# A change to a kernel

A Trainium2 kernel in Tile for eight cores. Each change is traced through the code before it is run; then its result is given, and at the end why.

## The inputs

From the reference program:

~~~python
kernel_name = 'mk_cond_seq_d2_seqx_r2_52c14e'
~~~

The reference program's inputs, by name, type and shape, before any split over the cores:

~~~text
x: bfloat16 [8, 512, 512]
cond_1024: bfloat16 [8, 512]
L0_cond_g1: bfloat16 [512]
L0_cond_w_ada1: bfloat16 [1024, 512]
L0_cond_b_ada1: bfloat16 [1024]
L0_cond_w_qkv: bfloat16 [1536, 512]
L0_cond_b_qkv: bfloat16 [1536]
L0_cond_w_proj: bfloat16 [512, 512]
L0_cond_b_proj: bfloat16 [512]
L0_cond_g2: bfloat16 [512]
L0_cond_w_ada2: bfloat16 [1024, 512]
L0_cond_b_ada2: bfloat16 [1024]
L0_cond_w_fc1: bfloat16 [2048, 512]
L0_cond_b_fc1: bfloat16 [2048]
L0_cond_w_fc2: bfloat16 [512, 2048]
L0_cond_b_fc2: bfloat16 [512]
L1_cond_norm1_w: bfloat16 [512]
L1_cond_film1_w: bfloat16 [512, 1024]
L1_cond_film1_b: bfloat16 [1024]
L1_cond_q_w: bfloat16 [512, 512]
L1_cond_q_b: bfloat16 [512]
L1_cond_k_w: bfloat16 [512, 512]
L1_cond_k_b: bfloat16 [512]
L1_cond_v_w: bfloat16 [512, 512]
L1_cond_v_b: bfloat16 [512]
L1_cond_proj_w: bfloat16 [512, 512]
L1_cond_proj_b: bfloat16 [512]
L1_cond_norm2_w: bfloat16 [512]
L1_cond_film2_w: bfloat16 [512, 1024]
L1_cond_film2_b: bfloat16 [1024]
L1_cond_mlp_w1: bfloat16 [512, 2048]
L1_cond_mlp_b1: bfloat16 [2048]
L1_cond_mlp_w2: bfloat16 [2048, 512]
L1_cond_mlp_b2: bfloat16 [512]
~~~

## The kernel

This version passes the check below. Parts that the changes do not touch are left out, as marked.

~~~python
from contextlib import ExitStack
from concourse import mybir
import concourse.bass as bass
from concourse.libnrt import PhysicalAddress, get_dma_mask_from_physical, logical_to_physical_core_id
from concourse.kernels.custom_comms.operand import DstId, remote_transfer
AF = mybir.ActivationFunctionType
ALU = mybir.AluOpType
AX = mybir.AxisListType
BF = mybir.dt.bfloat16
F16 = mybir.dt.float16
F32 = mybir.dt.float32
I16 = mybir.dt.int16
ALL8 = ("core_a", "core_b", "hbm")
AB = ("core_a", "core_b")
GROUPS = [list(range(8))]
def input_shard_spec():
    return {
        "x": (ALL8, None, None),
        "L0_cond_w_ada1": (ALL8, None),
        "L0_cond_b_ada1": (ALL8,),
        "L0_cond_w_ada2": (ALL8, None),
        "L0_cond_b_ada2": (ALL8,),
# ... lines 23 to 36 left out
def kernel(tc, ins, outs):
    nc = tc.nc
    out = outs[0]
    V, S, G, T = nc.vector, nc.scalar, nc.gpsimd, nc.tensor
    ET = mybir.EngineType
    L0 = lambda n: ins["L0_cond_" + n]
    L1 = lambda n: ins["L1_cond_" + n]
    with ExitStack() as es:
        es.enter_context(tc.manual_schedule())
# ... lines 46 to 50 left out
        gp = es.enter_context(tc.psum_pool(name="gp", bufs=2))
# ... lines 52 to 58 left out
        def gps(dt=F32, n=512):
            return gp.tile([128, n], dt, name="g", tag="g")
        def load(eng, pool, shape, nm, ap):
            t = pool.tile(shape, BF, name=nm)
            eng.dma_start(out=t[:], in_=ap)
            return t
# ... lines 65 to 72 left out
        def brow(nm, ap):
            return load(nc.sync, cp, [128, 512], nm, ap.partition_broadcast(128))
        def after(dma, inst):
            tc.add_manual_dep(dma.ins, inst.ins.name,
                              mybir.DependencyInfo(mybir.DependencyClass.Sync, mybir.DependencyReason.DATA),
                              reason="keep bulk loads behind a small exchange")
        idb = cp.tile([128, 128], BF, name="idb")
        idf = cp.tile([128, 128], F32, name="idf")
        idh = cp.tile([128, 128], F16, name="idh")
        onf = cp.tile([128, 128], F32, name="onf")
        onbb = cp.tile([128, 128], BF, name="onbb")
# ... lines 84 to 91 left out
        cnt = cp.tile([1, 6], F32, name="cnt")
        for i, n in enumerate((1024 * 512, 1536 * 512, 1024 * 512, 512 * 512, 2048 * 512, 2048 * 512)):
            V.memset(cnt[:, i:i + 1], 1.0 / n)
        mhalf = cp.tile([128, 4], F32, name="mhalf")
        V.memset(mhalf[:], -0.5)
        m1536 = cp.tile([128, 1], F32, name="m1536")
        V.memset(m1536[:], -1536.0)
        p1536 = cp.tile([128, 1], F32, name="p1536")
        V.memset(p1536[:], 1536.0)
        selz = cp.tile([128, 4, 32], BF, name="selz")
# ... lines 102 to 104 left out
        bmask = cp.tile([128, 32], BF, name="bmask")
# ... lines 106 to 108 left out
        def rstd_of(ss, n):
            ms = sp.tile([128, 4], F32, name="ms", tag="ms")
            G.tensor_scalar(out=ms[:, :n], in0=ss, scalar1=1e-6, scalar2=None, op0=ALU.add)
            rs = sp.tile([128, 4], F32, name="rstd", tag="rstd")
            G.tensor_tensor(out=rs[:, :n], in0=ms[:, :n], in1=mhalf[:, :n], op=ALU.pow)
            return rs
        def transpose4(src, dst, eng, pool=None):
            ps = (pool or gps)(BF)
            for k in range(4):
                T.transpose(ps[:, 128 * k:128 * k + 128], src[:, 128 * k:128 * k + 128], idb[:])
            v = ps[:].rearrange("p (k c) -> p k c", c=128)
            if eng is S:
                S.activation(dst, v, AF.Copy)
            else:
                V.tensor_copy(dst, v)
        x1a = cp.tile([1, 8, 2], F32, name="x1a")
        x1b = cp.tile([1, 8, 4], F32, name="x1b")
        e1r = st.tile([1, 8, 128], BF, name="e1r")
        e2r = cp.tile([1, 8, 640], BF, name="e2r")
        w1_ = wp.tile([128, 8192], BF, name="w1", tag="w1")
        qkvT = w1_[:, 0:6144].rearrange("p (r f) -> p r f", r=8)
        projT = w1_[:, 6144:8192].rearrange("p (r f) -> p r f", r=8)
        fc1T = wp.tile([128, 8, 1024], BF, name="fc1T", tag="w2")
        fc2T = wp.tile([128, 8, 1024], BF, name="fc2T", tag="w3")
        aw = wp.tile([128, 8, 520], BF, name="aw")
        xdT = rp.tile([128, 4, 512], BF, name="xdT", tag="b")
        turn = [0]
        ring = [(ap_, "sc"), (op_, "po"), (ap_, "sc"), (op_, "pz")]
        def sps(dt=F32, n=512):
            turn[0] += 1
            pool, tag = ring[turn[0] % len(ring)]
            return pool.tile([128, n], dt, name="sps", tag=tag)
# ... lines 141 to 146 left out
        with ss_:
            def share(dst, src, i, acq, **kw):
                kw = kw or dict(repeat="R p f -> S p R f")
                inc = cc.remote_dma_broadcast_einops(dst, src, remote_sem=cc.sems[i], **kw)
                cc.wait_inc(cc.sems[i], inc, acquire=[acq])
            junk = st.tile([128, 1024], BF, name="junk")
            acc = st.tile([128, 2], F32, name="acc")
            accb = st.tile([128, 4], F32, name="accb")
            def sums(a, c0, n, dst, i):
                ps = sps()
                T.matmul(ps[0:1, 0:n], onf[:, 0:1], a[:, 0:n], start=True, stop=True)
                x = st.tile([1, 4], F32, name="x1s%d" % i)
                r = V.tensor_tensor(out=x[:, 0:n], in0=ps[0:1, 0:n], in1=cnt[:, c0:c0 + n], op=ALU.mult)
                share(dst[:], x[:, 0:n], i, dst[:])
                return r
            V.tensor_reduce(out=acc[:, 0:1], in_=wa1[:], axis=AX.X, op=ALU.add, apply_absolute_value=True)
            S.activation(junk[:, 0:768], wqkv[:], AF.Abs, accum_out=acc[:, 1:2])
            cm = st.tile([8, 4], F32, name="cm")
# ... lines 165 to 168 left out
            xt = rp.tile([128, 4, 512], BF, name="xt")
# ... lines 170 to 178 left out
            wpj = s2.tile([128, 4, 256], BF, name="wpj")
# ... lines 180 to 182 left out
            stg = cp.tile([56, 128], BF, name="stg")
# ... lines 184 to 197 left out
            cqh = st.tile([8, 512], F16, name="cqh")
            cq = st.tile([8, 512], BF, name="cq")
            V.tensor_scalar(out=cqh[:], in0=cc_[:], scalar1=cm[:, 2:3], scalar2=1536.0, op0=ALU.mult, op1=ALU.add)
            V.tensor_scalar(out=cq[:], in0=cqh[:], scalar1=1536.0, scalar2=cm[:, 1:2], op0=ALU.subtract, op1=ALU.mult)
            cT = s2.tile([128, 2, 4, 8], BF, name="cT")
# ... lines 203 to 212 left out
            def scales(xr, n, nm):
                ps = sps()
                T.matmul(ps[:, 0:8 * n], onf[0:1, :], xr[:].rearrange("p r f -> p (r f)"), start=True, stop=True)
                isw = cp.tile([128, n], F32, name="isw" + nm)
                sw = cp.tile([128, n], F32, name="sw" + nm)
                V.tensor_reduce(out=isw[:], in_=ps[:, 0:8 * n].rearrange("p (r f) -> p f r", r=8), axis=AX.X,
                                op=ALU.add)
                V.tensor_scalar(out=isw[:], in0=isw[:], scalar1=1e-5, scalar2=None, op0=ALU.max)
                V.reciprocal(sw[:], isw[:])
                return isw, sw
            def tern(w, sc, n, nm, pool=st):
                y = pool.tile([128, n], F16, name="y" + nm)
                V.tensor_scalar(out=y[:], in0=w[:], scalar1=sc, scalar2=1536.0, op0=ALU.mult, op1=ALU.add)
                V.tensor_scalar(out=y[:], in0=y[:], scalar1=1537.0, scalar2=1535.0, op0=ALU.min, op1=ALU.max)
                return y
            def tpost(y, nb):
                ps = sps(F16, 1024)
                for j in range(nb):
                    T.transpose(ps[:, 128 * j:128 * j + 128], y[:, 128 * j:128 * j + 128], idh[:])
                return ps
            def tpevac(ps, nb, dst, eng):
                v = ps[:, 0:128 * nb].rearrange("p (j c) -> p j c", c=128)
                if eng is V:
                    V.tensor_scalar(out=dst, in0=v, scalar1=1536.0, scalar2=None, op0=ALU.subtract)
                else:
                    S.activation(dst, v, AF.Identity, bias=m1536[:, 0:1])
            ssx = st.tile([128, 4], F32, name="ssx")
# ... lines 240 to 242 left out
            xn = rp.tile([128, 4, 512], BF, name="xn", tag="a")
# ... lines 244 to 246 left out
            a1T = st.tile([128, 4, 128], BF, name="a1T")
# ... lines 248 to 253 left out
            e1 = st.tile([8, 128], BF, name="e1")
# ... lines 255 to 257 left out
            qkvS = st.tile([128, 768], BF, name="qkvS")
# ... lines 259 to 265 left out
            def tpb(srcs, nm):
                ps = sps(BF, 1024)
                for j, s in enumerate(srcs):
                    T.transpose(ps[:, 128 * j:128 * j + 128], s, idb[:])
                r = s2.tile([128, 128 * len(srcs)], BF, name=nm)
                S.activation(r[:], ps[:, 0:128 * len(srcs)], AF.Copy)
                return r
            blk = lambda w, k: w[:, 128 * k:128 * k + 128]
            wqT = tpb([blk(wq, k) for k in range(4)], "wqT")
            wvT = tpb([blk(wv, k) for k in range(4)], "wvT")
# ... lines 276 to 279 left out
            vec = cp.tile([128, 56], F32, name="vec")
            vqb = cp.tile([128, 8], BF, name="vqb")
            projS = st.tile([128, 256], BF, name="projS")
# ... lines 283 to 286 left out
            vrep = s2.tile([128, 4, 8], BF, name="vrep")
            V.tensor_copy(vrep[:], vqb[:, 4:8].unsqueeze(2).to_broadcast([128, 4, 8]))
            pe2 = ap_.tile([128, 1024], F32, name="pe2", tag="sc")
            paw = ap_.tile([128, 1024], F32, name="paw", tag="sc")
# ... lines 291 to 294 left out
            def modrows(er, gb, nm, pool, eng):
                ps = pool()
                T.matmul(ps[:], onb[0:1, :], er[:, 0:4, 0:128], start=True, stop=True)
                a = cp.tile([128, 512], BF, name="modA" + nm)
# ... lines 299 to 301 left out
                b = cp.tile([128, 512], BF, name="modB" + nm)
# ... lines 303 to 308 left out
            xm = [wk_.tile([128, 512], BF, name="xm", tag="xm", bufs=4) for _ in range(4)]
            mq = [sp.tile([128, 3, 2], F32, name="mq", tag="mq") for _ in range(2)]
            ym = [None] * 4
            def mul_a(t, E=V):
                E.tensor_tensor(out=xm[t][:], in0=xn[:, t], in1=A1[:], op=ALU.mult)
            def add_b(t, E=V):
                E.tensor_tensor(out=xm[t][:], in0=xm[t][:], in1=B1[:], op=ALU.add)
# ... lines 316 to 327 left out
            a2T = s2.tile([128, 4, 128], BF, name="a2T")
# ... lines 329 to 338 left out
            e2 = s2.tile([8, 640], BF, name="e2")
            e2f = s2.tile([8, 640], F32, name="e2f")
            aws = s2.tile([128, 520], BF, name="aws")
# ... lines 342 to 352 left out
            def amax(t):
                V.tensor_reduce(out=mq[t // 2][:, 0, t % 2:t % 2 + 1], in_=xm[t][:], axis=AX.X, op=ALU.max,
                                apply_absolute_value=True)
            def step(p):
                V.tensor_scalar(out=mq[p][:, 1], in0=mq[p][:, 0], scalar1=1e-5, scalar2=1.0 / 127, op0=ALU.max,
                                op1=ALU.mult)
            def inv(p):
                V.reciprocal(mq[p][:, 2], mq[p][:, 1])
            def qy(t, E):
                ym[t] = wk_.tile([128, 512], F16, name="qy", tag="qy", bufs=3)
                s_ = mq[t // 2][:, 2, t % 2:t % 2 + 1]
                if E is S:
                    S.activation(ym[t][:], xm[t][:], AF.Identity, scale=s_, bias=p1536[:, 0:1])
                else:
                    V.tensor_scalar(out=ym[t][:], in0=xm[t][:], scalar1=s_, scalar2=1536.0, op0=ALU.mult, op1=ALU.add)
            xqs = [None] * 4
            def finq(t):
                xq = xqs[t] = wk_.tile([128, 512], BF, name="xq", tag="xq", bufs=3)
                V.tensor_scalar(out=xq[:], in0=ym[t][:], scalar1=1536.0, scalar2=mq[t // 2][:, 1, t % 2:t % 2 + 1],
                                op0=ALU.subtract, op1=ALU.mult)
            def fint(t, eng):
                transpose4(xqs[t][:], xdT[:, :, 128 * t:128 * t + 128], eng)
# ... lines 375 to 391 left out
            WQ = qkvT.rearrange("p (k h) c -> p k (h c)", h=2)
            WP = projT.rearrange("p (k h) c -> p k (h c)", h=2)
            qT = rp.tile([128, 4, 512], BF, name="qT", tag="c")
            kT = rp.tile([128, 4, 512], BF, name="kT", tag="d")
            vv = rp.tile([128, 4, 512], BF, name="vv", tag="e")
            isa = lambda i: iswa[:, i:i + 1]
            isb = lambda i: iswb[:, i:i + 1]
            def proj_q(g, hf):
                tk = slice(256 * hf, 256 * hf + 256)
                ps = gps(n=256)
                for k in range(4):
                    T.matmul(ps[:], WQ[:, k, 128 * g:128 * g + 128], xdT[:, k, tk], start=(k == 0), stop=(k == 3))
                V.tensor_scalar(out=qT[:, g, tk], in0=ps[:], scalar1=isa(1), scalar2=col("bqk", g), op0=ALU.mult,
                                op1=ALU.add)
            def proj_k(g, c=slice(0, 512)):
                ps = gps(n=c.stop - c.start)
                for k in range(4):
                    T.matmul(ps[:], WQ[:, k, 512 + 128 * g:640 + 128 * g], xdT[:, k, c], start=(k == 0), stop=(k == 3))
                V.tensor_scalar(out=kT[:, g, c], in0=ps[:], scalar1=isa(1), scalar2=col("bqk", 4 + g), op0=ALU.mult,
                                op1=ALU.add)
            def proj_v(t, ps):
                for k in range(4):
                    T.matmul(ps[:], xdT[:, k, 128 * t:128 * t + 128], WQ[:, k, 1024:1536], start=(k == 0),
                             stop=(k == 3))
            def evac_v(t, ps):
                V.scalar_tensor_tensor(out=vv[:, t], in0=ps[:], scalar=isa(1), in1=bvb[:], op0=ALU.mult, op1=ALU.add)
            col = lambda nm, i: vec[:, rows[nm] + i:rows[nm] + i + 1]
            vps = [op_.tile([128, 512], F32, name="vps", tag=tg) for tg in ("po", "pz")]
            proj_q(0, 0)
# ... lines 421 to 427 left out
        def values2(t):
            ps = vps[1] if t == 1 else gps()
            proj_v(t, ps)
            evac_v(t, ps)
        yf1 = [s2.tile([128, 1024], F16, name="yf1")]
        yf2 = s2.tile([128, 1024], F16, name="yf2")
        G.tensor_scalar(out=yf1[0][:], in0=wf1[:], scalar1=swb[:, 2:3], scalar2=1536.0, op0=ALU.mult, op1=ALU.add)
        G.tensor_scalar(out=yf1[0][:], in0=yf1[0][:], scalar1=1535.0, scalar2=1537.0, op0=ALU.max, op1=ALU.min)
        def tern_fc2():
            G.tensor_scalar(out=yf2[:], in0=wf2[:], scalar1=swb[:, 3:4], scalar2=1536.0, op0=ALU.mult, op1=ALU.add)
            G.tensor_scalar(out=yf2[:], in0=yf2[:], scalar1=1535.0, scalar2=1537.0, op0=ALU.max, op1=ALU.min)
        fc1S = s2.tile([128, 1024], BF, name="fc1S")
        def share_fc1():
            ps = gps(F16, 1024)
            for j in range(8):
                T.transpose(ps[:, 128 * j:128 * j + 128], yf1[0][:, 128 * j:128 * j + 128], idh[:])
            tpevac(ps, 8, fc1S[:].rearrange("p (c j) -> p j c", j=8), V)
            share(fc1T[:], fc1S[:], 6, fc1T[:])
        def share_fc2():
            fc2S = s2.tile([128, 2, 512], BF, name="fc2S")
            ps = gps(F16, 1024)
            for j in range(8):
                T.transpose(ps[:, 128 * j:128 * j + 128], yf2[:, 128 * j:128 * j + 128], idh[:])
            tpevac(ps, 8, fc2S[:].rearrange("p k (c j) -> p j k c", j=4), V)
            share(fc2T[:], fc2S[:].rearrange("p k f -> p (k f)"), 8, fc2T[:])
        e2b = cp.tile([128, 8, 128], BF, name="e2b")
        bvp = cp.tile([128, 512], BF, name="bvp")
        A2 = cp.tile([128, 512], BF, name="modA2")
        B2 = e2b[:, 4:8].rearrange("p r c -> p (r c)")
        ucol = cp.tile([128, 4], F32, name="ucol")
        fcol = [cp.tile([128, 8], F32, name="fcol%d" % i) for i in range(2)]
        e2d = nc.dram_tensor("e2d", [8, 640], BF, kind="Internal").ap()
# ... lines 460 to 479 left out
        def keep_warm(n):
            ps = gps()
            for _ in range(n):
                T.matmul(ps[:], idb[:], bvb[:], start=True, stop=True)
        oT = [rp.tile([128, 4, 256], BF, name="oT%d" % i, tag="f%d" % i) for i in range(2)]
        zs = [cp.tile([128, 256], BF, name="zs%d" % i) for i in range(2)]
        odT = rp.tile([128, 4, 512], BF, name="odT", tag="a")
        x1, x2, x3 = [None] * 4, [None] * 4, [None] * 4
        xdT2 = rp.tile([128, 4, 512], BF, name="xdT2", tag="b")
        SC0 = 32 ** -0.5
        def sumsq(xs, E=S):
            n = len(xs)
            ss = sp.tile([128, 2], F32, name="ss", tag="ss")
            for i, x in enumerate(xs):
                j = wk_.tile([128, 512], BF, name="sqj", tag="qj")
                if E is V:
                    V.scalar_tensor_tensor(out=j[:], in0=x[:], scalar=1.0 / 512, in1=x[:], op0=ALU.mult, op1=ALU.mult,
                                           accum_out=ss[:, i:i + 1])
                    continue
                S.activation(j[:], x[:], AF.Square, scale=512 ** -0.5, accum_out=ss[:, i:i + 1])
            return rstd_of(ss[:, 0:n], n)
        def quant2(xs, dsts, E=V):
            n = len(xs)
            m = sp.tile([128, 3, 2], F32, name="q2", tag="q2")
# ... lines 504 to 508 left out
            for i, x in enumerate(xs):
                y = wk_.tile([128, 512], F16, name="qy", tag="qy", bufs=3)
# ... lines 511 to 518 left out
        def attn_out(ts, pool, E=V):
            hf, n = ts[0] // 2, len(ts)
            tt = lambda t: slice(128 * t, 128 * t + 128)
            def t4(x):
                ps = pool(BF)
                for k in range(4):
                    T.transpose(ps[:, 128 * k:128 * k + 128], x[:, 128 * k:128 * k + 128], idb[:])
                return ps
            def evac(dst, pss, E=V):
                for t, ps in zip(ts, pss):
                    v = ps[:].rearrange("p (k c) -> p k c", c=128)
                    if E is S:
                        S.activation(dst[:, :, tt(t)], v, AF.Copy)
                    else:
                        V.tensor_copy(dst[:, :, tt(t)], v)
            pzs, xb = [], []
            for t in ts:
                tk = slice(128 * (t % 2), 128 * (t % 2) + 128)
                pz = pool(BF, 1024)
                T.transpose(pz[:, 512:640], zs[hf][:, tk], idb[:])
                for g in range(4):
                    T.transpose(pz[:, 128 * g:128 * g + 128], oT[hf][:, g, tk], idb[:])
                pzs.append(pz)
                x = res.tile([128, 512], F32, name="res", tag="res")
                G.tensor_tensor(out=x[:], in0=xt[:, t], in1=bpb[:], op=ALU.add)
                xb.append(x)
            yield
            rz = sp.tile([128, 2, 4, 4], F32, name="rz", tag="rz")
            ot = []
            for i in range(n):
                zv = pzs[i][:, 512:640].rearrange("p (h r) -> p r h", h=4)
                V.reciprocal(rz[:, i, :, 0:2], zv[:, 0:4, 2:4])
                V.reciprocal(rz[:, i, :, 2:4], zv[:, 0:4, 0:2])
            for i in range(n):
                o = wk_.tile([128, 512], BF, name="ot", tag="ot")
                V.tensor_tensor(out=o[:].rearrange("p (a d) -> p a d", d=32),
                                in0=pzs[i][:, 0:512].rearrange("p (a d) -> p a d", d=32),
                                in1=rz[:, i].rearrange("p g h -> p (g h)").unsqueeze(2).to_broadcast([128, 16, 32]),
                                op=ALU.mult)
                ot.append(o)
            yield
            oq = [wk_.tile([128, 512], BF, name="oq", tag="oq") for _ in ts]
            quant2(ot, oq)
            yield
            pss = []
            for i in range(n):
                pss.append(t4(oq[i]))
                yield
            evac(odT, pss)
            yield
            pss = []
            for t in ts:
                ps = pool()
                for k in range(4):
                    T.matmul(ps[:], odT[:, k, tt(t)], WP[:, k], start=(k == 0), stop=(k == 3))
                pss.append(ps)
                yield
            for i, t in enumerate(ts):
                x1[t] = res.tile([128, 512], F32, name="res", tag="res")
                V.scalar_tensor_tensor(out=x1[t][:], in0=pss[i][:], scalar=isb(1), in1=xb[i][:], op0=ALU.mult, op1=ALU.add)
            rs = sumsq([x1[t] for t in ts], E)
            yield
            xm = [wk_.tile([128, 512], BF, name="xm", tag="xm", bufs=4) for _ in ts]
            for i, t in enumerate(ts):
                V.scalar_tensor_tensor(out=xm[i][:], in0=x1[t][:], scalar=rs[:, i:i + 1], in1=A2[:], op0=ALU.mult,
                                       op1=ALU.mult)
                G.tensor_tensor(out=x1[t][:], in0=x1[t][:], in1=bf2b[:], op=ALU.add)
            for i in range(n):
                V.tensor_tensor(out=xm[i][:], in0=xm[i][:], in1=B2, op=ALU.add)
            xq = [wk_.tile([128, 512], BF, name="xq", tag="xq", bufs=3) for _ in ts]
            quant2(xm, xq)
            yield
            pss = []
            for i in range(n):
                pss.append(t4(xq[i]))
                yield
            evac(xdT2, pss, E)
        pp = att.enter_context(tc.sbuf_pool(name="pp", bufs=4, reuse_waits="tile"))
        fb = att.enter_context(tc.sbuf_pool(name="fb", bufs=1, reuse_waits="tile"))
        def unit(i):
            if i < 8:
                return 0, i // 2, range(2 * (i % 2), 2 * (i % 2) + 2), slice(0, 256)
            t = (i - 8) // 4
            return 1, (i - 8) % 4, range(4), slice(128 * t, 128 * t + 128)
        P = {}
        def scores(i):
            hf, g, kts, c = unit(i)
            nq = c.stop - c.start
            sc = [ap_.tile([128, 2, len(kts), nq], F32, name="sc", tag="sc") for _ in range(2)]
            for k, kt in enumerate(kts):
                for h in range(4):
                    hp = slice(32 * h, 32 * h + 32)
                    T.matmul(sc[h // 2][:, h % 2, k], kT[hp, g, 128 * kt:128 * kt + 128],
                             qT[hp, g, 256 * hf + c.start:256 * hf + c.stop], start=True, stop=True)
            for pr in range(2):
                p = P[i, pr] = pp.tile([128, 2, len(kts), nq], BF, name="pt", tag="pt")
                S.activation(p[:], sc[pr][:], AF.Exp, scale=SC0)
        pacc = {}
        def av(i, pr):
            hf, g, kts, c = unit(i)
            nq = c.stop - c.start
            if pr == 0 and kts[0] == 0:
                if hf == 0 or g % 2 == 0:
                    pacc["o"] = op_.tile([128, 256 // nq, nq], F32, name="po", tag="po")
                if g == 0:
                    pacc["z"] = op_.tile([128, nq], F32, name="pz", tag="pz")
            po, pz = pacc["o"][:, g % 2 if hf else 0], pacc["z"]
            for k, kt in enumerate(kts):
                for j in range(2):
                    h = 2 * pr + j
                    T.matmul(po[32 * h:32 * h + 32, :], vv[:, kt, 128 * g + 32 * h:128 * g + 32 * h + 32], P[i, pr][:, j, k],
                             start=(kt == 0), stop=(kt == 3))
                for j in range(2):
                    z = 32 * ((2 * pr + j + 2) % 4)
                    T.matmul(pz[z:z + 32, :], selz[:, g], P[i, pr][:, j, k], start=(kt == 0 and g == 0),
                             stop=(kt == 3 and g == 3))
            if pr == 1 and kts[-1] == 3:
                if hf == 0:
                    S.activation(oT[0][:, g], po[:], AF.Copy)
                elif g % 2:
                    S.activation(oT[1][:, g - 1:g + 1, c], pacc["o"][:], AF.Copy)
                if g == 3:
                    if hf == 0:
                        V.tensor_copy(zs[0][:], pz[:])
                    else:
                        S.activation(zs[1][:, c], pz[:], AF.Copy)
        nrm = cp.tile([128, 4], F32, name="nrm")
        def norms(src, n, i, c):
            ps = gps(n=n)
            for g in range(4):
                T.matmul(ps[32 * g:32 * g + 32, :], bmask[:], sqs[src, g][:, c], start=True, stop=True)
            V.tensor_reduce(out=nrm[:, i:i + 1], in_=ps[:], axis=AX.X, op=ALU.max)
        sqs = {}
        def square(src, g, c):
            if (src, g) not in sqs:
                sqs[src, g] = pp.tile([128, 512], BF, name="sq", tag="sq", bufs=8)
            G.tensor_tensor(out=sqs[src, g][:, c], in0=(qT, kT)[src][:, g, c], in1=(qT, kT)[src][:, g, c], op=ALU.mult)
        def guard_flag(hf):
            c = slice(256 * hf, 256 * hf + 256)
            norms(0, 256, 0, c)
            yield
            if hf == 0:
                norms(1, 512, 1, slice(0, 512))
                yield
            V.tensor_tensor(out=nrm[:, 2:3], in0=nrm[:, 0:1], in1=nrm[:, 1:2], op=ALU.mult)
            ps = gp.tile([1, 128], F32, name="g", tag="g")
            T.transpose(ps[:], nrm[:, 2:3], idf[:])
            V.tensor_reduce(out=nrm[0:1, 3:4], in_=ps[:], axis=AX.X, op=ALU.max)
            flag = cp.tile([1, 1], mybir.dt.int32, name="flag%d" % hf)
            V.tensor_scalar(out=flag[:], in0=nrm[0:1, 3:4], scalar1=64.0 * 64.0 * 32.0, scalar2=None, op0=ALU.is_gt)
            late["flag", hf] = flag
        def true_max(ts):
            hf, c0 = ts[0] // 2, 128 * (ts[0] % 2)
            fl = nc.values_load(late["flag", hf][:], min_val=0, max_val=1,
                                skip_runtime_bounds_check_because="is_gt gives 0 or 1")
            flat = lambda t: t[:].rearrange("p g c -> p (g c)")
            with tc.If(fl > 0, preferred_fallthrough_block=False):
                V.memset(zs[hf][:, c0:c0 + 128 * len(ts)], 1.0)
                with tc.For_i(0, 4) as g, tc.For_i(0, len(ts)) as t:
                    qg = fb.tile([128, 128], BF, name="qg", tag="qg")
                    V.tensor_copy(qg[:], flat(qT)[:, bass.ds(g * 512 + t * 128 + (256 * hf + c0), 128)])
                    kg = fb.tile([128, 512], BF, name="kg", tag="kg")
                    V.tensor_copy(kg[:], flat(kT)[:, bass.ds(g * 512, 512)])
                    vg = fb.tile([128, 4, 128], BF, name="vg", tag="vg")
                    V.tensor_copy(vg[:], vv[:, :, bass.ds(g * 128, 128)])
                    og = fb.tile([128, 128], BF, name="og", tag="og")
                    for h in range(4):
                        hp = slice(32 * h, 32 * h + 32)
                        ps = gps()
                        T.matmul(ps[:], qg[hp, :], kg[hp, :], start=True, stop=True)
                        m = fb.tile([128, 4], F32, name="fm", tag="fm")
                        V.tensor_reduce(out=m[:, 0:1], in_=ps[:], axis=AX.X, op=ALU.max)
                        V.tensor_scalar(out=m[:, 1:2], in0=m[:, 0:1], scalar1=-SC0, scalar2=None, op0=ALU.mult)
                        p = fb.tile([128, 512], BF, name="fp", tag="fp")
                        S.activation(p[:], ps[:], AF.Exp, bias=m[:, 1:2], scale=SC0, accum_out=m[:, 2:3])
                        V.reciprocal(m[:, 3:4], m[:, 2:3])
                        V.tensor_scalar(out=p[:], in0=p[:], scalar1=m[:, 3:4], scalar2=None, op0=ALU.mult)
                        pT = fb.tile([128, 4, 128], BF, name="fpT", tag="fpT")
                        transpose4(p[:], pT[:], V)
                        po = gps(n=128)
                        for kt in range(4):
                            T.matmul(po[hp, :], vg[:, kt, 32 * h:32 * h + 32], pT[:, kt], start=(kt == 0),
                                     stop=(kt == 3))
                        V.tensor_copy(og[hp, :], po[hp, :])
                    V.tensor_copy(flat(oT[hf])[:, bass.ds(g * 256 + t * 128 + c0, 128)], og[:])
        def seq(*fs):
            for f in fs:
                r = f()
                if r is not None:
                    yield from r
                yield
        qa, qb = slice(0, 256), slice(256, 512)
        rows2 = second_rows()
        gA, gB = guard_flag(0), guard_flag(1)
        late["pool"] = gps
        lp = lambda *a: late["pool"](*a)
        oA, oB, oC = attn_out((0, 1), gps), attn_out((2,), lp, S), attn_out((3,), lp, S)
        def kproj(g):
            proj_k(g)
            square(1, g, slice(0, 512))
        def qproj(g, hf):
            proj_q(g, hf)
            square(0, g, (qa, qb)[hf])
        go_ = lambda g: (lambda: next(g, None))
        warm = lambda: keep_warm(2)
        plan = {
            0: [lambda: kproj(1), lambda: qproj(1, 0), tern_fc2], 1: [lambda: values2(2), lambda: values2(3), lambda: kproj(2)],
            2: [lambda: qproj(2, 0), go_(rows2)], 3: [go_(rows2), share_fc1],
            4: [lambda: kproj(3), lambda: qproj(3, 0)], 5: [go_(rows2), lambda: qproj(0, 1), go_(gA)],
            6: [lambda: qproj(1, 1), go_(gA), share_fc2], 7: [go_(gA), lambda: qproj(2, 1)],
            8: [lambda: qproj(3, 1), go_(oA), go_(oA), go_(oA)], 9: [warm], 10: [go_(oA), go_(oA), go_(oA), go_(gB)],
            11: [go_(gB), go_(oA), go_(oA), go_(oA)], 12: [warm], 13: [go_(oB), go_(oB), go_(oA)], 14: [warm],
            15: [go_(oA), go_(oA), go_(oA), go_(oB)],
        }
        n = 16
        scores(0)
        finq(2)
        finq(3)
        proj_v(1, vps[1])
        keep_warm(2)
        fint(2, V)
        fint(3, V)
        evac_v(0, vps[0])
        proj_k(0, slice(256, 512))
        keep_warm(2)
        evac_v(1, vps[1])
        square(0, 0, qa)
        square(1, 0, slice(0, 512))
        for i in range(n):
            if i + 1 < n:
                scores(i + 1)
            for f in plan.get(i, ()):
                f()
            av(i, 0)
            av(i, 1)
            if i == 7:
                for _ in rows2:
                    pass
                cstack.close()
                true_max((0, 1))
            if i == 11:
                for _ in gB:
                    pass
                true_max((2,))
        for _ in oA:
            pass
        keep_warm(3)
        true_max((3,))
        att.close()
        g6 = es.enter_context(tc.psum_pool(name="g6", bufs=6, reuse_waits="tile"))
        hp_ = es.enter_context(tc.sbuf_pool(name="hp", bufs=1, reuse_waits="tile"))
        def gps6(dt=F32, n=512):
            return g6.tile([128, n], dt, name="g6", tag="g6")
        F1 = fc1T[:].rearrange("p (k h) c -> p k (h c)", h=2)
        F2 = fc2T[:].rearrange("p r (k c) -> p (r k) c", k=2)
        hT = [None, None]
        hm = [None, None]
        trs = [None, None]
        def fc(hf, W, src, bias, scale, absmax):
            tk = slice(256 * hf, 256 * hf + 256)
            hT[hf] = hp_.tile([128, 16, 256], BF, name="hT", tag="hT%d" % hf)
            if absmax:
                trs[hf] = hp_.tile([128, 4, 256], BF, name="tr", tag="tr", bufs=2)
            for j in range(16):
                ps = gps6(n=256)
                for k in range(4):
                    T.matmul(ps[:], W[:, k, 128 * j:128 * j + 128], src[:, k, tk], start=(k == 0), stop=(k == 3))
                if scale is None:
                    S.activation(hT[hf][:, j], ps[:], AF.Gelu, bias=col(bias, j))
                else:
                    S.activation(hT[hf][:, j], ps[:], AF.Gelu, bias=col(bias, j), scale=scale)
                yield
        def habs(hf, c):
            ab = trs[hf]
            if c > 0:
                ab = hp_.tile([128, 4, 256], BF, name="ab", tag="ab", bufs=2)
            V.tensor_scalar(out=ab[:].bitcast(I16), in0=hT[hf][:, 4 * c:4 * c + 4].bitcast(I16), scalar1=0x7FFF,
                            scalar2=None, op0=ALU.bitwise_and)
            if c > 0:
                V.tensor_tensor(out=trs[hf][:], in0=trs[hf][:], in1=ab[:], op=ALU.max)
        def hquant(hf):
            tr = trs[hf]
            for n in (2, 1):
                V.tensor_tensor(out=tr[:, 0:n], in0=tr[:, 0:n], in1=tr[:, n:2 * n], op=ALU.max)
            yield
            ps = gps(BF, 256)
            for i in range(2):
                T.transpose(ps[:, 128 * i:128 * i + 128], tr[:, 0, 128 * i:128 * i + 128], idb[:])
            yield
            m = hm[hf] = sp.tile([128, 8], F32, name="hm", tag="hm")
            V.tensor_reduce(out=m[:, 0:2], in_=ps[:].rearrange("p (i c) -> p i c", c=128), axis=AX.X, op=ALU.max)
            V.tensor_scalar(out=m[:, 2:4], in0=m[:, 0:2], scalar1=1e-5, scalar2=1.0 / 127, op0=ALU.max, op1=ALU.mult)
            V.reciprocal(m[:, 4:6], m[:, 2:4])
            dg = [wk_.tile([128, 128], BF, name="dg", tag="dg") for _ in range(2)]
            for i in range(2):
                V.tensor_scalar(out=dg[i][:], in0=idb[:], scalar1=m[:, 4 + i:5 + i], scalar2=None, op0=ALU.mult)
            sq = sp.tile([128, 2], BF, name="hs", tag="hs")
            V.tensor_copy(sq[:], m[:, 4:6])
            yield
            ps = gps(n=256)
            for i in range(2):
                T.matmul(ps[:, 128 * i:128 * i + 128], onbb[:], dg[i][:], start=True, stop=True)
            yield
            sb = wk_.tile([128, 256], BF, name="sb", tag="sb")
            V.tensor_copy(sb[:], ps[:])
            V.reciprocal(m[:, 2:4], sq[:])
            V.tensor_scalar(out=m[:, 6:8], in0=m[:, 2:4], scalar1=isb(3), scalar2=None, op0=ALU.mult)
            yield
            def scaled(c, E):
                hy = hp_.tile([128, 4, 256], F16, name="hy", tag="hy", bufs=3)
                E.tensor_tensor(out=hy[:], in0=hT[hf][:, 4 * c:4 * c + 4],
                                in1=sb[:].unsqueeze(1).to_broadcast([128, 4, 256]), op=ALU.mult)
                return hy
            last = scaled(3, G)
            for c in range(4):
                hy = scaled(c, V) if c < 3 else last
                V.tensor_scalar(out=hT[hf][:, 4 * c:4 * c + 4], in0=hy[:], scalar1=12582912.0, scalar2=12582912.0,
                                op0=ALU.add, op1=ALU.subtract)
                yield
        def fc2(t):
            hf, i = t // 2, t % 2
            ps = gps6()
            for j in range(16):
                T.matmul(ps[:], hT[hf][:, j, 128 * i:128 * i + 128], F2[:, j], start=(j == 0), stop=(j == 15))
                if j % 4 == 3:
                    yield
            x2[t] = res.tile([128, 512], F32, name="res", tag="res")
            V.scalar_tensor_tensor(out=x2[t][:], in0=ps[:], scalar=hm[hf][:, 6 + i:7 + i], in1=x1[t][:], op0=ALU.mult,
                                   op1=ALU.add)
        hT1 = rp.tile([128, 4, 512], BF, name="hT1", tag="c")
        hT2 = rp.tile([128, 4, 512], BF, name="hT2", tag="b")
        def filmed(x, t, dst, f, E=V):
            rs = sumsq([x])
            yield
            xn_ = wk_.tile([128, 512], BF, name="xnf", tag="xn1")
            (G if E is S and t == 0 else V).tensor_scalar(out=xn_[:], in0=x[:], scalar1=rs[:, 0:1], scalar2=None, op0=ALU.mult)
            yield
            ps = gps(BF)
            for k in range(4):
                T.transpose(ps[:, 128 * k:128 * k + 128], xn_[:, 128 * k:128 * k + 128], idb[:])
            for k in range(4):
                d, v = dst[:, k, 128 * t:128 * t + 128], ps[:, 128 * k:128 * k + 128]
                if E is S:
                    S.activation(d, v, AF.Identity, scale=f[:, k:k + 1], bias=f[:, 4 + k:5 + k])
                    continue
                V.tensor_scalar(out=d, in0=v, scalar1=f[:, k:k + 1], scalar2=f[:, 4 + k:5 + k], op0=ALU.mult, op1=ALU.add)
        TT = rp.tile([128, 4, 512], BF, name="TT", tag="d")
        vp = rp.tile([128, 4, 512], BF, name="vp", tag="e")
        def l1_tt(hf):
            tk = slice(256 * hf, 256 * hf + 256)
            for g in range(4):
                ps = gps6(n=256)
                for k in range(4):
                    T.matmul(ps[:], aw[:, 2 * k + g // 2, 128 * (g % 2):128 * (g % 2) + 128], hT1[:, k, tk],
                             start=(k == 0), stop=(k == 3))
                S.activation(TT[:, g, tk], ps[:], AF.Identity, bias=ucol[:, g:g + 1])
        def l1_vp(t):
            ps = gps6()
            for k in range(4):
                T.matmul(ps[:], hT1[:, k, 128 * t:128 * t + 128], aw[:, 2 * k:2 * k + 2, 264:520], start=(k == 0),
                         stop=(k == 3))
            S.activation(vp[:, t], ps[:], AF.Copy)
            G.tensor_tensor(out=x2[t][:], in0=x2[t][:], in1=bvp[:], op=ALU.add)
        def l1_attn(t):
            ps = gps6()
            for g in range(4):
                T.matmul(ps[:], TT[:, g, 128 * t:128 * t + 128], hT1[:, g], start=(g == 0), stop=(g == 3))
            sc = 512 ** -0.5
            m = sp.tile([128, 4], F32, name="am", tag="am")
            V.tensor_reduce(out=m[:, 0:1], in_=ps[:], axis=AX.X, op=ALU.max)
            V.tensor_scalar(out=m[:, 1:2], in0=m[:, 0:1], scalar1=-sc, scalar2=None, op0=ALU.mult)
            p = wk_.tile([128, 512], BF, name="p1", tag="p1", bufs=3)
            S.activation(p[:], ps[:], AF.Exp, bias=m[:, 1:2], scale=sc, accum_out=m[:, 2:3])
            yield
            pT = wk_.tile([128, 4, 128], BF, name="pT", tag="pT")
            transpose4(p[:], pT[:], V)
            yield
            po = gps6()
            for kt in range(4):
                T.matmul(po[:], pT[:, kt], vp[:, kt], start=(kt == 0), stop=(kt == 3))
            V.reciprocal(m[:, 3:4], m[:, 2:3])
            yield
            x3[t] = res.tile([128, 512], F32, name="res", tag="res")
            V.scalar_tensor_tensor(out=x3[t][:], in0=po[:], scalar=m[:, 3:4], in1=x2[t][:], op0=ALU.mult, op1=ALU.add)
        def mlp1_out(t):
            hf, i = t // 2, t % 2
            ov = out.rearrange("b (p t) f -> p b t f", t=4)
            for c in ((slice(0, 512),) if t < 2 else (slice(0, 256), slice(256, 512))):
                n = c.stop - c.start
                ps = gps6(n=n)
                for j in range(16):
                    T.matmul(ps[:], hT[hf][:, j, 128 * i:128 * i + 128], m2[:, j, c], start=(j == 0), stop=(j == 15))
                    if j % 4 == 3:
                        yield
                ot = hp_.tile([128, n], BF, name="fo", tag="fo%d%d" % (t, c.start))
                V.tensor_tensor(out=ot[:], in0=ps[:], in1=x3[t][:, c], op=ALU.add)
                pieces.append((ot[:], gas[t][c.start // 256], ov[:, :, t, c]))
        m1 = wp.tile([128, 4, 2048], BF, name="m1", tag="w1")
        m2 = wp.tile([128, 16, 512], BF, name="m2", tag="w2")
        slots = lambda v: v.rearrange("p (r f) -> p r f", r=8)
        wide = aw[:].rearrange("p r f -> p (r f)")
        gas = [[fc2T[:, :, 0:512]], [fc2T[:, :, 512:1024]],
               [slots(wide[:, 0:2048]), slots(wide[:, 2048:4096])],
               [slots(TT[:].rearrange("p k c -> p (k c)")), slots(vp[:].rearrange("p k c -> p (k c)"))]]
        pieces = []
        def go(main, *others):
            i = 0
            for _ in main:
                for g, at in others:
                    for a in at:
                        if a == i:
                            next(g, None)
                i += 1
            for g, at in others:
                for a in at:
                    if a >= i:
                        next(g, None)
        late["pool"] = gps6
        def each(f, *args):
            for a in args:
                f(*a)
                yield
        bA, bB = each(habs, *[(0, c) for c in range(4)]), each(habs, *[(1, c) for c in range(4)])
        next(oC)
        next(oC)
        next(oB)
        next(oB)
        go(fc(0, F1, xdT2, "bf1", isb(2), True), (oC, (0,)), (oB, (1, 2)), (oC, (6, 6, 9, 10)), (oB, (10,)), (oC, (11,)),
           (oB, (14, 14)))
        keep_warm(8)
        for f in (oC, bA):
# ... lines 950 to 987 left out
        at = [l1_attn(t) for t in range(4)]
        fl = []
        def second_film(t):
            fl.append(filmed(x3[t], t, hT2, fcol[1]))
            if t < 3:
                next(fl[t])
# ... lines 994 to 1020 left out
        def bias2(t):
            G.tensor_tensor(out=x3[t][:], in0=x3[t][:], in1=mb2b[:], op=ALU.add)
# ... lines 1023 to 1049 left out
~~~

## The check

Each version is built for the chip and then run in the instruction-level simulator with its race detector on. The run must end, and the outputs must be finite and agree with the reference within bounds. A version can fail by a data race, a semaphore race, a deadlock, NaN or inf, wrong values, a read of memory that it has not written, or a refusal by the build. The simulator fills memory that was never written with NaN and refuses most reads of bytes that still belong to an earlier tile. Tile gives a tile its slot at its first write; tiles of one tag take their slots in the order in which the code first writes them, while other ready work may be reordered; a deadlock over slots is found when the kernel is built.

## Change 1, to the kernel above

~~~diff
--- before.py
+++ after.py
@@ -726,9 +726,9 @@
             2: [lambda: qproj(2, 0), go_(rows2)], 3: [go_(rows2), share_fc1],
             4: [lambda: kproj(3), lambda: qproj(3, 0)], 5: [go_(rows2), lambda: qproj(0, 1), go_(gA)],
             6: [lambda: qproj(1, 1), go_(gA), share_fc2], 7: [go_(gA), lambda: qproj(2, 1)],
-            8: [lambda: qproj(3, 1), go_(oA), go_(oA), go_(oA)], 9: [warm], 10: [go_(oA), go_(oA), go_(oA), go_(gB)],
-            11: [go_(gB), go_(oA), go_(oA), go_(oA)], 12: [warm], 13: [go_(oB), go_(oB), go_(oA)], 14: [warm],
-            15: [go_(oA), go_(oA), go_(oA), go_(oB)],
+            8: [lambda: qproj(3, 1), go_(oA), go_(oA), go_(oA)], 9: [warm], 10: [go_(oA), go_(oA), go_(oA)],
+            11: [go_(gB), go_(oA), go_(oA), go_(gB), go_(oA)], 12: [go_(oA), warm], 13: [warm, go_(oB)], 14: [warm, go_(oB)],
+            15: [warm, go_(oA), go_(oA), go_(oA), go_(oB)],
         }
         n = 16
         scores(0)
~~~

### Trace

1. The diff has one hunk, inside the `plan` dictionary.
 - Unit 10 loses its `go_(gB)`.
 - Unit 11 goes from gB, oA, oA, oA to gB, oA, oA, gB, oA.
 - Unit 12 becomes `go_(oA), warm`.
 - Unit 13 becomes `warm, go_(oB)`, and unit 14 `warm, go_(oB)`.
 - Unit 15 gains a leading `warm`.
 - All three generators and `keep_warm` take PSUM tiles of pool `gp`, tag "g", `bufs=2`. The SBUF tags res, xm, xq, qy, rz and ot are touched too.

2. Trips of `oA = attn_out((0, 1), gps)`, with n = 2:
 - 1: pz transposes; 2: `rz`, `ot`; 3: first `quant2`.
 - 4 and 5: one `t4` each; 6: `evac(odT, pss)`.
 - 7 and 8: one WP matmul group each.
 - 9: `x1[t]` and `sumsq`; 10: xm and second `quant2`.
 - 11 and 12: `t4`; 13: last evac.
 
 New plan: unit 8 runs trips 1 to 3, unit 10 runs 4 to 6, unit 11 runs 7, 8, 9, unit 12 runs 10, and unit 15 runs 11 to 13. All thirteen are still taken, in order.

3. Trips of `gB = guard_flag(1)`: the first does `norms(0, 256, 0, c)` and yields. Since hf = 1 skips `norms(1, ...)`, the second runs to the end: the multiply into `nrm[:, 2:3]`, `ps = gp.tile([1, 128], F32, name="g", tag="g")`, `T.transpose(ps[:], nrm[:, 2:3], idf[:])`, `V.tensor_reduce(out=nrm[0:1, 3:4], in_=ps[:], ...)`, then the flag. Both trips now fall in unit 11. Is the flag set before `true_max((2,))`? Yes: that call follows the unit 11 list and `for _ in gB`.

4. Are the squares ready for the later `norms`? `qproj(3, 1)` is in unit 8 and the others are earlier, so the reads of `sqs[0, g][:, 256:512]` have writers. This place is sound.

5. Slots of tag "g" by hand through unit 11, calling the two slots A and B.
 - Trip 6 of oA in unit 10 has read both `t4` tiles, so both slots are free.
 - gB trip 1: the norms tile takes A; the V reduce in the same trip reads it and frees A.
 - oA trip 7: `ps = pool()` takes one slot, and four matmuls write it. It is kept in `pss`, unread.
 - oA trip 8: the second `ps` takes the other slot. It is kept in `pss`, unread.
 - gB trip 2: the [1, 128] tile is first written by `T.transpose`. It needs a third slot of two.

6. Who frees one? The only readers of the two `pss` tiles are `V.scalar_tensor_tensor(out=x1[t][:], in0=pss[i][:], ...)` in oA trip 9, which the code issues after gB trip 2. Could Vector get there first? In program order its queue holds the `nrm` multiply, the reduce of the transpose's output, the flag, then the two x1 instructions. The reduce waits for the transpose, the transpose for a slot, the slot for x1, and x1 stands behind the reduce. The Trainium skill's tensor engine page states that VectorE is strict FIFO, so x1 cannot pass the reduce.

7. Could the scheduler lift x1 ahead? Its inputs, `pss[i]`, `xb[i]` and `isb(1)`, do not depend on gB, so a free reordering could. But the kernel enters `tc.manual_schedule()`, which points to the written order being kept. The old plan ran gB's second trip before trip 7, with its reduce emptying the tile before the two `pss` tiles were both held. The cycle is therefore new.

8. Remaining places. In unit 12, `warm` takes one slot after trip 9 has freed both. In unit 13, oB's first trip holds one `pz` tile into unit 14, where `warm` cycles on the other slot and trip 2 reads `pz`: two suffice. oB reads tile 2 of `oT[1]` and `zs[1]`, which `av(11, 1)` and `true_max((2,))` finished. In unit 15, `warm` precedes oA's two `t4` tiles, read at trip 13. xm has four buffers, and oA's trip 10 merely moves ahead of oB's first trips. The body of `quant2` is partly left out, and no finding rests on it.

9. Weighing: the only fault is in unit 11, where three tiles of tag "g" need two slots and the release sits behind the third tile's own reader on Vector. It does not depend on data or timing once the written order holds, and it would be met while the slots are being assigned. The forecast is a deadlock found by the build; the remaining doubt is a scheduler that moves x1 forward.

Verdict before the run: it deadlocks (chance of passing: 5 in 100).

### Result

The version deadlocked.

~~~text
concourse.bass_interp.DeadlockException: Deadlock detected!
Tile g_1406 (needed by I-1407, InstMatmult from kernel.py::665) is waiting for a slot of tag 'g' (without tag= or offset=, a tile's tag is its name) of pool 'gp' (bufs=2); all of that tag's slots are held by g_1395, g_1400.
If the tiles on a line above must be live at the same time, raise bufs= for their tag or give some of them another tag.
Core 0, ins I-1408, InstTensorReduce from kernel.py::666 deadlocked waiting for instruction I-1407, InstMatmult from kernel.py::665 to complete in instruction I-1408
Core 0, ins I-1410, InstTensorScalarPtr from kernel.py::668 deadlocked waiting for instruction I-1408, InstTensorReduce from kernel.py::666 to complete in instruction I-1410
Core 0, ins I-1412, InstTensorScalarPtr from kernel.py::578 deadlocked waiting for instruction I-1410, InstTensorScalarPtr from kernel.py::668 to start in instruction I-1412
Core 0, ins I-1414, InstTensorScalarPtr from kernel.py::578 deadlocked waiting for instruction I-1412, InstTensorScalarPtr from kernel.py::578 to start in instruction I-1414
Core 0, ins I-1417, InstTensorScalarPtr from kernel.py::496 deadlocked waiting for instruction I-1412, InstTensorScalarPtr from kernel.py::578 to complete in instruction I-1417
Core 0, ins I-1417, InstTensorScalarPtr from kernel.py::496 deadlocked waiting for instruction I-1414, InstTensorScalarPtr from kernel.py::578 to start in instruction I-1417
Core 0, ins I-1419, InstTensorScalarPtr from kernel.py::496 deadlocked waiting for instruction I-1417, InstTensorScalarPtr from kernel.py::496 to start in instruction I-1419
Core 0, ins I-1421, InstTensorScalarPtr from kernel.py::111 deadlocked waiting for instruction I-1419, InstTensorScalarPtr from kernel.py::496 to complete in instruction I-1421
Core 0, ins I-1421, InstTensorSca
~~~

## Trying a fix

Steps 5 and 6 found this: g_1395 and g_1400 are the two `pss` tiles, g_1406 the [1, 128] tile of transpose I-1407; reduce I-1408 and flag I-1410 stand ahead of x1's I-1412 and I-1414. The last line is cut. gB's second trip must follow oA's ninth.

~~~diff
--- before.py
+++ after.py
@@ -728,5 +728,5 @@
             6: [lambda: qproj(1, 1), go_(gA), share_fc2], 7: [go_(gA), lambda: qproj(2, 1)],
             8: [lambda: qproj(3, 1), go_(oA), go_(oA), go_(oA)], 9: [warm], 10: [go_(oA), go_(oA), go_(oA)],
-            11: [go_(gB), go_(oA), go_(oA), go_(gB), go_(oA)], 12: [go_(oA), warm], 13: [warm, go_(oB)], 14: [warm, go_(oB)],
+            11: [go_(gB), go_(oA), go_(oA), go_(oA), go_(gB)], 12: [go_(oA), warm], 13: [warm, go_(oB)], 14: [warm, go_(oB)],
             15: [warm, go_(oA), go_(oA), go_(oA), go_(oB)],
         }
~~~

The two x1 instructions now read `pss` before gB's multiply, transpose and reduce, so at most two "g" tiles are live in unit 11. The flag is still written before `true_max((2,))`. Units 12 to 15 keep the changed order: one `pz` beside one warm tile, then two `t4` tiles. The left-out part of `quant2` and the buffer counts of some SBUF pools are the small remaining risk. Chance of passing: 94 in 100.

The patched version passed the check.

The run confirms that the build and the simulator accept the new order in unit 11 and the untouched units 12 to 15; the patched version was not run on a chip. The patch cures the fault. It gives up only the place of gB's second trip between oA's eighth and ninth. "must follow oA's ninth" is too strong: step 7 shows the old plan running that trip before oA's seventh. The printed code shows no other place to mend.

## Why change 1 failed

The deciding rule is that, where the written order is kept, a third tile of a tag with `bufs=2` can be written only after a holder's last access, and that access may not stand on its engine behind work that needs the third tile. The count comes from the code, the order on Vector from the message. Before the change, gB's [1, 128] PSUM tile was emptied before the two `pss` tiles were both held.

On a chip. The build stops while the instructions are being ordered, so no program exists and nothing reaches a chip.

The trace in hindsight. The forecast was right, for the right cause. Step 5 decided it, and step 6 closed the cycle through Vector's order. Step 7 rested on the name `tc.manual_schedule()` and left open whether the x1 instructions could be moved ahead; the message settles that they were not. The new units 12 to 15 of step 8 stand unchanged in the patched version, which passed the same check, so that doubt is settled for the simulator.

To carry over. When steps sharing one tag are interleaved anew, list at each step the tiles still to be read; if they fill `bufs` and a step takes another tile, check that the last reader that frees a slot does not itself wait, by its data or behind other work on its engine, for work that needs the new tile.
